# Second layernorm's statistics moved: row sums on VectorE, squared deviations on ScalarE, inverse root by power on GpSimd

A Trainium2 kernel in raw Bass, reviewed for correctness before it was run.

## The reference

~~~python
import numpy as np
import jax
import jax.numpy as jnp
def _softmax(x, axis=-1):
    return jax.nn.softmax(x, axis=axis)
def _gelu(x):
    return jax.nn.gelu(x, approximate=True)
def _silu(x):
    return jax.nn.silu(x)
def _sigmoid(x):
    return jax.nn.sigmoid(x)
def _layernorm(x, axis=-1, eps=1e-05):
    m = jnp.mean(x, axis=axis, keepdims=True)
    v = jnp.var(x, axis=axis, keepdims=True)
    return (x - m) / jnp.sqrt(v + eps)
def _scatter_add(tgt, idx, src, axis=0):
    return tgt.at[idx].add(src)
def _segment_sum(src, seg, n):
    return jax.ops.segment_sum(src, seg, n)
kernel_name = 'mk_metaformer_d1_conv_nchw512_r2_175e06'
def setup_inputs(seed: int=0):
    np.random.seed(seed)
    _w = jnp.asarray
    def _rec_inputs():
        import jax
        import jax.numpy as jnp
        _gk = jax.random.key(seed)
        x = -0.0002928 + 1 * jax.random.normal(jax.random.fold_in(_gk, 1), (2, 256, 32, 32), jnp.float32)
        return x
    x = _rec_inputs()
    def _L0_conv_setup():
        import jax, jax.numpy as jnp
        import numpy as np
        B, C, H, W = (2, 256, 32, 32)
        TC = 128
        def _w(k, o, i):
            return jax.random.normal(k, (o, i), jnp.float32) * (1.0 / np.sqrt(i))
        def _proj(x, w, g, b):
            y = jnp.einsum('oc,bcn->bon', w, x)
            return jax.nn.relu(y * g[None, :, None] + b[None, :, None])
        key = jax.random.key(seed)
        ks = jax.random.split(key, 8)
        ones = lambda n: jnp.ones((n,), jnp.float32)
        zeros = lambda n: jnp.zeros((n,), jnp.float32)
        return {'x': jax.random.normal(ks[0], (B, C, H, W), jnp.float32), 'q_w1': _w(ks[1], TC, C), 'q_g1': ones(TC), 'q_b1': zeros(TC), 'q_w2': _w(ks[2], TC, TC), 'q_g2': ones(TC), 'q_b2': zeros(TC), 'k_w1': _w(ks[3], TC, 2 * C), 'k_g1': ones(TC), 'k_b1': zeros(TC), 'k_w2': _w(ks[4], TC, TC), 'k_g2': ones(TC), 'k_b2': zeros(TC), 'v_w': _w(ks[5], TC, 2 * C), 'v_g': ones(TC), 'v_b': zeros(TC), 'o_w': _w(ks[6], C, TC), 'o_g': ones(C), 'o_b': zeros(C)}
    _L0_conv_all = _L0_conv_setup()
    _L0_conv_in = {k: v for k, v in _L0_conv_all.items() if k in ('q_w1', 'q_g1', 'q_b1', 'q_w2', 'q_g2', 'q_b2', 'k_w1', 'k_g1', 'k_b1', 'k_w2', 'k_g2', 'k_b2', 'v_w', 'v_g', 'v_b', 'o_w', 'o_g', 'o_b')}
    del _L0_conv_all
    def _L0_ffn_setup():
        import jax, jax.numpy as jnp
        import numpy as np
        B, L, D, H, E, K = (8, 4096, 256, 1024, 8, 2)
        SCALE = 0.02
        key = jax.random.key(seed)
        ks = jax.random.split(key, 6)
        return {'x': jax.random.normal(ks[0], (B, L, D), dtype=jnp.float32), 'Wg': jax.random.normal(ks[1], (D, E), dtype=jnp.float32) * SCALE, 'W1': jax.random.normal(ks[2], (E, D, H), dtype=jnp.float32) * SCALE, 'b1': jax.random.normal(ks[3], (E, H), dtype=jnp.float32) * SCALE, 'W2': jax.random.normal(ks[4], (E, H, D), dtype=jnp.float32) * SCALE, 'b2': jax.random.normal(ks[5], (E, D), dtype=jnp.float32) * SCALE}
    _L0_ffn_all = _L0_ffn_setup()
    _L0_ffn_in = {k: v for k, v in _L0_ffn_all.items() if k in ('Wg', 'W1', 'b1', 'W2', 'b2')}
    del _L0_ffn_all
    return {'x': x, 'L0_conv_q_w1': _L0_conv_in['q_w1'], 'L0_conv_q_g1': _L0_conv_in['q_g1'], 'L0_conv_q_b1': _L0_conv_in['q_b1'], 'L0_conv_q_w2': _L0_conv_in['q_w2'], 'L0_conv_q_g2': _L0_conv_in['q_g2'], 'L0_conv_q_b2': _L0_conv_in['q_b2'], 'L0_conv_k_w1': _L0_conv_in['k_w1'], 'L0_conv_k_g1': _L0_conv_in['k_g1'], 'L0_conv_k_b1': _L0_conv_in['k_b1'], 'L0_conv_k_w2': _L0_conv_in['k_w2'], 'L0_conv_k_g2': _L0_conv_in['k_g2'], 'L0_conv_k_b2': _L0_conv_in['k_b2'], 'L0_conv_v_w': _L0_conv_in['v_w'], 'L0_conv_v_g': _L0_conv_in['v_g'], 'L0_conv_v_b': _L0_conv_in['v_b'], 'L0_conv_o_w': _L0_conv_in['o_w'], 'L0_conv_o_g': _L0_conv_in['o_g'], 'L0_conv_o_b': _L0_conv_in['o_b'], 'L0_ffn_Wg': _L0_ffn_in['Wg'], 'L0_ffn_W1': _L0_ffn_in['W1'], 'L0_ffn_b1': _L0_ffn_in['b1'], 'L0_ffn_W2': _L0_ffn_in['W2'], 'L0_ffn_b2': _L0_ffn_in['b2']}
def reference(x, L0_conv_q_w1, L0_conv_q_g1, L0_conv_q_b1, L0_conv_q_w2, L0_conv_q_g2, L0_conv_q_b2, L0_conv_k_w1, L0_conv_k_g1, L0_conv_k_b1, L0_conv_k_w2, L0_conv_k_g2, L0_conv_k_b2, L0_conv_v_w, L0_conv_v_g, L0_conv_v_b, L0_conv_o_w, L0_conv_o_g, L0_conv_o_b, L0_ffn_Wg, L0_ffn_W1, L0_ffn_b1, L0_ffn_W2, L0_ffn_b2):
    import jax
    import jax.numpy as jnp
    def _L0_conv_ref(x, q_w1, q_g1, q_b1, q_w2, q_g2, q_b2, k_w1, k_g1, k_b1, k_w2, k_g2, k_b2, v_w, v_g, v_b, o_w, o_g, o_b):
        import jax, jax.numpy as jnp
        import numpy as np
        B, C, H, W = (2, 256, 32, 32)
        TC = 128
        def _w(k, o, i):
            return jax.random.normal(k, (o, i), jnp.float32) * (1.0 / np.sqrt(i))
        def _proj(x, w, g, b):
            y = jnp.einsum('oc,bcn->bon', w, x)
            return jax.nn.relu(y * g[None, :, None] + b[None, :, None])
        b, c, h, w = x.shape
        n = h * w
        xf = x.reshape(b, c, n)
        g_vec = jnp.mean(jax.nn.softmax(xf, axis=2) * xf, axis=2)
        g_map = jnp.broadcast_to(g_vec[:, :, None], (b, c, n))
        kv_in = jnp.concatenate([g_map, xf], axis=1)
        q = _proj(_proj(xf, q_w1, q_g1, q_b1), q_w2, q_g2, q_b2)
        k = _proj(_proj(kv_in, k_w1, k_g1, k_b1), k_w2, k_g2, k_b2)
        v = _proj(kv_in, v_w, v_g, v_b)
        tc = q.shape[1]
        sim = jnp.einsum('bcn,bcm->bnm', q, k) * tc ** (-0.5)
        attn = jax.nn.softmax(sim, axis=-1)
        ctx = jnp.einsum('bnm,bcm->bcn', attn, v)
        out = _proj(ctx, o_w, o_g, o_b)
        return out.reshape(b, -1, h, w)
    def _L0_ffn_ref(x, Wg, W1, b1, W2, b2):
        import jax, jax.numpy as jnp
        import numpy as np
        B, L, D, H, E, K = (8, 4096, 256, 1024, 8, 2)
        SCALE = 0.02
        b, l, d = x.shape
        xt = x.reshape(-1, d)
        T = xt.shape[0]
        gate = jax.nn.softmax(xt @ Wg, axis=-1)
        topv, topi = jax.lax.top_k(gate, K)
        topv = topv / (jnp.sum(topv, axis=-1, keepdims=True) + 1e-06)
        scores = jnp.zeros((T, E), dtype=xt.dtype).at[jnp.arange(T)[:, None], topi].set(topv)
        out = jnp.zeros_like(xt)
        for e in range(E):
            h = jax.nn.gelu(xt @ W1[e] + b1[e], approximate=False)
            ye = h @ W2[e] + b2[e]
            out = out + ye * scores[:, e:e + 1]
        return out.reshape(b, l, d)
    def _gn(v, G=32, eps=1e-05):
        B_, C_, H_, W_ = v.shape
        g = v.reshape(B_, G, C_ // G, H_, W_)
        m = jnp.mean(g, axis=(2, 3, 4), keepdims=True)
        s = jnp.var(g, axis=(2, 3, 4), keepdims=True)
        return ((g - m) / jnp.sqrt(s + eps)).reshape(v.shape)
    def _ln_c(v, eps=1e-06):
        m = jnp.mean(v, axis=1, keepdims=True)
        s = jnp.var(v, axis=1, keepdims=True)
        return (v - m) / jnp.sqrt(s + eps)
    def _ln_t(v, eps=1e-05):
        m = jnp.mean(v, axis=-1, keepdims=True)
        s = jnp.var(v, axis=-1, keepdims=True)
        return (v - m) / jnp.sqrt(s + eps)
    def _to_tokens(v):
        B_, C_, H_, W_ = v.shape
        return v.reshape(B_, C_, H_ * W_).transpose(0, 2, 1)
    def _from_tokens(t, like):
        B_, C_, H_, W_ = like.shape
        return t.transpose(0, 2, 1).reshape(B_, C_, H_, W_)
    x = x + _L0_conv_ref(_ln_c(x), L0_conv_q_w1, L0_conv_q_g1, L0_conv_q_b1, L0_conv_q_w2, L0_conv_q_g2, L0_conv_q_b2, L0_conv_k_w1, L0_conv_k_g1, L0_conv_k_b1, L0_conv_k_w2, L0_conv_k_g2, L0_conv_k_b2, L0_conv_v_w, L0_conv_v_g, L0_conv_v_b, L0_conv_o_w, L0_conv_o_g, L0_conv_o_b)
    t = _to_tokens(x)
    t = t + _L0_ffn_ref(_ln_t(t), L0_ffn_Wg, L0_ffn_W1, L0_ffn_b1, L0_ffn_W2, L0_ffn_b2)
    x = _from_tokens(t, x)
    return x
_drawn_inputs = setup_inputs
def setup_inputs(seed=0):
    import zlib
    import numpy as np
    out = dict(_drawn_inputs(seed))
    spreads = {'L0_conv_q_g1': (1.0, 0.6),
     'L0_conv_q_b1': (0.0, 0.8),
     'L0_conv_q_g2': (1.0, 0.6),
     'L0_conv_q_b2': (0.0, 0.8),
     'L0_conv_k_g1': (1.0, 0.6),
     'L0_conv_k_b1': (0.0, 0.8),
     'L0_conv_k_g2': (1.0, 0.6),
     'L0_conv_k_b2': (0.0, 0.8),
     'L0_conv_v_g': (1.0, 0.2),
     'L0_conv_v_b': (0.0, 0.1),
     'L0_conv_o_g': (1.0, 0.2),
     'L0_conv_o_b': (0.0, 0.1)}
    factors = {'L0_conv_q_w1': 8.0,
     'L0_conv_q_w2': 8.0,
     'L0_conv_k_w1': 8.0,
     'L0_conv_k_w2': 8.0,
     'L0_conv_v_w': 3.505,
     'L0_ffn_b1': 8.0,
     'L0_ffn_b2': 3.937}
    for name, (base, spread) in spreads.items():
        noise = np.random.default_rng([zlib.crc32(name.encode()), seed]).standard_normal(out[name].shape)
        drawn = base * np.exp(spread * noise) if base else spread * noise
        out[name] = jnp.asarray(drawn.astype(out[name].dtype))
    for name, factor in factors.items():
        out[name] = (out[name] * factor).astype(out[name].dtype)
    return out
~~~

## The kernel before

This version passed the check below.

Parts that the change does not touch are left out, as marked.

~~~python
from contextlib import ExitStack
import concourse.bass as bass
from concourse import mybir
F32 = mybir.dt.float32
F32R = mybir.dt.float32r
I32 = mybir.dt.int32
U32 = mybir.dt.uint32
ALU = mybir.AluOpType
ACT = mybir.ActivationFunctionType
AX = mybir.AxisListType
P = 128
B, C, N = 2, 256, 1024
TC = 128
KC = C // P
TOK = B * N
NBLK = TOK // P
UNIT = 512
UNITS = TOK // UNIT
BLKU = UNIT // P
E, H = 8, 1024
HJ = H // P
MBLK = TOK // P
LEAST = 2
BLOCKS = 2 * TOK // P + LEAST * E
TMAX = BLOCKS // 2
WIDE = 3
TILE = WIDE * P
TILES = TMAX + 3
SLOTS = TILES * WIDE
HALF = NBLK // 2
ROW = C + E
RING = 4
WCOLS = KC * H + HJ * C
PIECE = WCOLS // HJ
SCALE = float(TC) ** -0.5
CHAN_EPS, TOK_EPS, GATE_EPS = 1e-6, 1e-5, 1e-6
def metaformer_kernel(nc, x_tok_d, q1_d, q2_d, k1_d, k2_d, v_d, o_d, aff_d, og_d, ob_d,
                      wg_d, w1_d, b1_d, w2_d, b2_d, out_d):
    ctx = ExitStack()
    with ctx:
        def sb(name, shape, dt=F32, stack=ctx):
            return stack.enter_context(nc.sbuf_tensor(name, shape, dt))
        def sem(name):
            return ctx.enter_context(nc.semaphore(name))
        xs_d = nc.dram_tensor("xn_rows", (TOK, ROW), F32, kind="Internal").ap()
# ... lines 46 to 69 left out
        b1t = sb("b1t", [P, E * HJ])
        x1 = sb("x1", [P, NBLK, C])
        xn2 = sb("xn2", [P, NBLK, ROW])
        w_raw0 = sb("w_raw0", [P, WCOLS])
        with ExitStack() as s:
# ... lines 75 to 116 left out
        with s_y:
            ctx_hi = sb("ctx_hi", [P, UNIT], F32R, s_y)
            ctx_lo = sb("ctx_lo", [P, UNIT], F32R, s_y)
            o_tmp = sb("o_tmp", [P, 2, C], stack=s_y)
            wo_hi = sb("wo_hi", [P, C], F32R, s_y)
            wo_lo = sb("wo_lo", [P, C], F32R, s_y)
            ob = sb("ob", [P, C], stack=s_y)
        s_y2 = ctx.enter_context(ExitStack())
        y_sum = sb("y_sum", [P, WIDE, C], stack=s_y2)
        y_out = sb("y_out", [P, WIDE, C], stack=s_y2)
        xg = sb("xg", [P, WIDE, ROW], stack=s_y2)
        gmax = sb("gmax", [P, B, KC])
        gsum = sb("gsum", [P, B, KC])
        gdot = sb("gdot", [P, B, KC])
        gvec = sb("gvec", [P, B, KC])
        kbias = sb("kbias", [P, B])
        vbias = sb("vbias", [P, B])
        rmax = sb("rmax", [P, NBLK])
        rneg = sb("rneg", [P, NBLK])
        rsum = sb("rsum", [P, NBLK])
        rinv = sb("rinv", [P, NBLK])
        bst = sb("bst", [P, NBLK, 6])
        mv = sb("mv", [P, NBLK, 2])
        rv = sb("rv", [P, NBLK])
        rhv = sb("rhv", [P, NBLK])
        ri0 = sb("ri0", [P, NBLK], I32)
        rstd_i = sb("rstd_i", [P, NBLK], I32)
        rt = sb("rt", [P, NBLK])
        nmean = sb("nmean", [P, NBLK])
        nmr = sb("nmr", [P, NBLK])
        lg = sb("lg", [P, HALF, E])
        low = sb("low", [P, HALF, E + 2])
        gate = sb("gate", [P, HALF, E + 2])
        topp = sb("topp", [P, HALF, 2])
        g1 = sb("g1", [P, HALF])
        g2 = sb("g2", [P, HALF])
        top8 = sb("top8", [P, HALF, E])
        idx8 = sb("idx8", [P, HALF, E], U32)
        idxf = sb("idxf", [P, 2, HALF])
        topg = sb("topg", [P, 2, HALF])
        hot_e = sb("hot_e", [P, 2, HALF, E])
        scored = sb("scored", [P, 2, HALF, E])
        sel = sb("sel", [P, E, HALF])
        incl = sb("incl", [P, E, HALF])
        rank = sb("rank", [P, E, HALF])
        run = [sb(f"run{i}", [P, E]) for i in range(3)]
        blocks_i = sb("blocks_i", [P, 2, E], I32)
        parts_i = sb("parts_i", [P, 3, E], I32)
        parts = sb("parts", [P, 3, E + 1])
        before = sb("before", [P, 2, E + 1])
# ... lines 167 to 173 left out
        flags = sb("flags", [1, E])
        bounds = sb("bounds", [1, 2, E], I32)
        pos3 = sb("pos3", [P, 2, HALF, E])
        posf = sb("posf", [P, 2, HALF])
# ... lines 178 to 180 left out
        slot_t = sb("slot_t", [P, P])
        empty = sb("empty", [P, TILES, WIDE])
        row_in = sb("row_in", [P, TILES, WIDE], U32)
        row_out = sb("row_out", [P, TILES, WIDE], U32)
        idx_in = sb("idx_in", [P, WIDE], U32)
        idx_out = sb("idx_out", [P, WIDE], U32)
        banks = ctx.enter_context(nc.psum_tensor("banks", [P, 8, 512], F32))
        x_loaded = [sem(f"x_loaded{u}") for u in range(UNITS)]
        wq_loaded = sem("wq_loaded")
        conv_loaded = sem("conv_loaded")
        bias_loaded = sem("bias_loaded")
        w_loaded = [sem(f"w_loaded{i}") for i in range(2)]
        consts_made = sem("consts_made")
        ones_made = sem("ones_made")
        pool_step = sem("pool_step")
        newton_step = sem("newton_step")
        guess_ready = sem("guess_ready")
        rq_ready = sem("rq_ready")
        dve_step = sem("dve_step")
        var_ready = sem("var_ready")
        std_ready = sem("std_ready")
        rstd_ready = sem("rstd_ready")
        normed = sem("normed")
        normed_more = sem("normed_more")
        xn_turned = sem("xn_turned")
        xcn_ready = sem("xcn_ready")
        gmax_ready = sem("gmax_ready")
        gexp_ready = sem("gexp_ready")
        gvec_ready = sem("gvec_ready")
        gproj_ready = sem("gproj_ready")
        gbias_ready = sem("gbias_ready")
        proj_ready = sem("proj_ready")
# ... lines 213 to 229 left out
        o_taken = sem("o_taken")
        x1_ready = sem("x1_ready")
        nmr_ready = sem("nmr_ready")
        xn2_ready = sem("xn2_ready")
        xn2_more = sem("xn2_more")
        xt_ready = sem("xt_ready")
# ... lines 236 to 279 left out
        PROJ = ([(kind, b + i) for b in (0, 2) for kind in ("q1", "q2") for i in range(2)]
                + [(kind, b + i) for b in (0, 2) for kind, i in
                   (("k1", 0), ("v", 0), ("k1", 1), ("v", 1), ("k2", 0), ("k2", 1))])
        AT = {item: n for n, item in enumerate(PROJ)}
        GROUPS = NBLK // BLKU
        CTX_BANK = [6, 6, 6, 0]
        O_BANK = [7, 7, 7, 7, 1, 2, 3, 1]
        XT_BANK = [7, 7, 7, 5, 6, 7, 0, 5]
        LG_BANK, RANK_BANK, INV_BANK, TABLE_BANK = (4, 3), (2, 1), 6, 7
        TURN_BANK = [4, 6, 4, 6]
        DVE_NORMS = 2
        POOL_HOTS = 3
        ACT_HOTS = 6
        O_STEP = [9, 10, 14, 15]
# ... lines 294 to 306 left out
        def _(sp):
            def load_rows(u):
                sp.dma_start(x1[:, u * BLKU:(u + 1) * BLKU, :],
                             x_tok_d[u * UNIT:(u + 1) * UNIT, :].rearrange("(p j) c -> p j c", j=BLKU)
                             ).then_inc(x_loaded[u], 16)
# ... lines 312 to 327 left out
            def store_rows(half):
                sp.wait_ge(xn2_ready, (4, 12)[half])
                sp.wait_ge(xn2_more, 4)
                sp.wait_ge(scores_ready, half + 1)
                sp.dma_start(xs_d[half * HALF * P:(half + 1) * HALF * P, :]
                             .rearrange("(u p j) c -> p u (j c)", p=P, j=BLKU),
                             xn2[:, half * HALF:(half + 1) * HALF, :].rearrange("p (u j) c -> p u (j c)", j=BLKU)
                             ).then_inc(xs_stored, 16)
            store_rows(0)
            sp.wait_ge(x1_ready, NBLK)
            sp.dma_start(out_d[0:TOK, :].rearrange("(u p j) c -> p u (j c)", p=P, j=BLKU),
                         x1[:, :, :].rearrange("p (u j) c -> p u (j c)", j=BLKU)).then_inc(x1_stored, 16)
            store_rows(1)
            sp.wait_ge(lg_ready, NBLK // 2)
            load_expert(sp, 1)
            for e in range(2, E):
                sp.wait_ge(w_split, HJ * (e - 1))
                if e == 2:
                    sp.wait_ge(x_gathered, 16 * WIDE)
                load_expert(sp, e)
        @block.gpsimd
        def _(pool):
            pool.memset(ident[:, :], 0.0).then_inc(pool_step, 1)
            pool.memset(below[:, :], -1.0).then_inc(pool_step, 1)
            pool.memset(eps_c[:, :], CHAN_EPS).then_inc(consts_made, 1)
            pool.wait_ge(pool_step, 2)
            pool.affine_select(out=ident[:, :], in_=ident[:, :], compare_op=ALU.not_equal, fill=1.0, base=0,
                               pattern=[[-1, P]], channel_multiplier=1).then_inc(consts_made, 1)
            pool.affine_select(out=below[:, :], in_=below[:, :], compare_op=ALU.is_ge, fill=0.0, base=0,
                               pattern=[[-1, P]], channel_multiplier=1).then_inc(consts_made, 1)
            io = dict(allow_small_or_imprecise_dtypes=True)
            pool.iota(iota_r[:, :], [[1, P]], base=0, channel_multiplier=0, **io).then_inc(consts_made, 1)
            pool.iota(iota_e[:, :], [[1, E]], base=0, channel_multiplier=0, **io).then_inc(consts_made, 1)
            pool.iota(q_i[:, :], [[0, 1]], base=0, channel_multiplier=1).then_inc(consts_made, 1)
            pool.memset(seg[:, :, :], 1.0).then_inc(pool_step, 1)
            pool.memset(seg2[:, :, :], 1.0).then_inc(pool_step, 1)
            pool.memset(own[:, :], 1.0).then_inc(pool_step, 1)
            pool.wait_ge(pool_step, 5)
            pool.memset(seg[:, :, 0:1], 0.0).then_inc(consts_made, 1)
            pool.memset(seg2[:, :, 0:1], 0.0).then_inc(consts_made, 1)
            pool.memset(parts[:, :, 0:1], 0.0).then_inc(consts_made, 1)
# ... lines 369 to 377 left out
                      channel_multiplier=-BLKU, **io).then_inc(consts_made, 1)
            pool.iota(spare_row[:, :, :],
                      [[0, TILES], [P, WIDE]], base=TOK + 1, channel_multiplier=1, **io).then_inc(consts_made, 1)
            def row_norm(u):
                pool.wait_ge(rstd_ready, u + 1)
                for i in range(u * BLKU + DVE_NORMS, (u + 1) * BLKU):
                    pool.tensor_scalar(xn2[:, i, 0:C], x1[:, i, :], mv1[:, i, 0:1], rstd1[:, i:i + 1],
                                       ALU.subtract, ALU.mult).then_inc(normed_more, 1)
            for u in range(UNITS):
                row_norm(u)
            pool.dma_start(out_d[TOK:TOK + TILE, :].rearrange("(i p) c -> p i c", p=P),
                           x1[:, 0:WIDE, :]).then_inc(y_added, 16)
            steps = [0]
            def then(ins):
                steps[0] += 1
                ins.then_inc(newton_step, 1)
                pool.wait_ge(newton_step, steps[0])
            def inverse_std(g):
                c = slice(g * BLKU, (g + 1) * BLKU)
                y = rstd_i[:, c].bitcast(F32)
                pool.wait_ge(guess_ready, g + 1)
                for _ in range(3):
                    then(pool.tensor_tensor(rt[:, c], y, rhv[:, c], ALU.mult))
                    then(pool.tensor_tensor(rt[:, c], rt[:, c], y, ALU.mult))
                    then(pool.tensor_scalar(rt[:, c], rt[:, c], 1.5, None, ALU.add))
                    then(pool.tensor_tensor(y, rt[:, c], y, ALU.mult))
                pool.tensor_tensor(nmr[:, c], nmean[:, c], y, ALU.mult).then_inc(nmr_ready, 1)
            def token_norm(g):
                pool.wait_ge(nmr_ready, g + 1)
                for i in range(g * BLKU + 2, (g + 1) * BLKU):
                    pool.tensor_scalar(xn2[:, i, 0:C], x1[:, i, :], rstd_i[:, i:i + 1].bitcast(F32), nmr[:, i:i + 1],
                                       ALU.mult, ALU.add).then_inc(xn2_more, 1)
            def expert_scores(half):
                pool.wait_ge(norm_ready, half + 1)
                then(pool.tensor_tensor(topg[:, :, :], topp[:, :, :].rearrange("p i k -> p k i"),
                                        g2[:, :].unsqueeze(1).broadcast_to([P, 2, HALF]), ALU.mult))
                then(pool.tensor_tensor(scored[:, :, :, :], hot_e[:, :, :, :],
                                        topg[:, :, :].unsqueeze(3).broadcast_to([P, 2, HALF, E]), ALU.mult))
                pool.tensor_tensor(xn2[:, half * HALF:(half + 1) * HALF, C:], scored[:, 0, :, :], scored[:, 1, :, :],
                                   ALU.add).then_inc(scores_ready, 1)
            def row_hots(half):
                pool.wait_ge(rq_ready, half + 1)
                if half:
                    pool.wait_ge(inv_ready, half)
                for i in range(POOL_HOTS):
                    b = half * HALF + i
                    pool.tensor_scalar(hot_r[:, 0, i, :], iota_r[:, :], rf[:, 0, i:i + 1], token_id[:, b:b + 1],
                                       ALU.is_equal, ALU.mult).then_inc(hot_r_ready, 1)
            for g in range(GROUPS):
                inverse_std(g)
                if g < 2:
                    token_norm(g)
            for half in range(2):
                expert_scores(half)
                row_hots(half)
            def gather(n):
# ... lines 434 to 437 left out
                for i in range(WIDE):
                    pool.indirect_dma_start(xg[:, i, :], None, xs_d,
                                            bass.IndirectOffsetOnAxis(ap=idx_in[:, i:i + 1], axis=0)
                                            ).then_inc(x_gathered, 16)
# ... lines 442 to 460 left out
            def tile(t, e, block, width):
# ... lines 462 to 473 left out
                for i in range(width):
                    pool.indirect_dma_start(out_d, bass.IndirectOffsetOnAxis(ap=idx_out[:, i:i + 1], axis=0),
                                            y_out[:, i, :], None, compute_op=ALU.add).then_inc(y_added, 16)
                move_scores(t + 1)
            for e in range(E):
# ... lines 479 to 492 left out
        def _(act):
            act.wait_ge(consts_made, 14)
            act.activation(warm[:, :], eps_c[:, :], ACT.Sqrt)
            def root(u):
                act.wait_ge(var_ready, BLKU * (u + 1))
                act.activation(rstd1[:, u * BLKU:(u + 1) * BLKU], mv1[:, u * BLKU:(u + 1) * BLKU, 1], ACT.Sqrt,
                               bias=eps_c[:, :]).then_inc(std_ready, 1)
            def channels(u):
                act.wait_ge(xn_turned, u + 1)
                act.activation(x_cn[:, :, u * UNIT:(u + 1) * UNIT], banks[:, TURN_BANK[u]:TURN_BANK[u] + 2, :],
                               ACT.Copy).then_inc(xcn_ready, 1)
            def take(kind, u):
                n = AT[kind, u]
# ... lines 506 to 515 left out
                g = {"q1": 0, "q2": 2, "k1": 4, "k2": 6, "v": 8}[kind]
                bias = {"k1": kbias[:, b:b + 1], "v": vbias[:, b:b + 1]}.get(kind, aff[:, g + 1:g + 2])
                act.activation(dst[:, :], banks[:, n % 4, :], ACT.Relu, bias=bias, scale=aff[:, g:g + 1]
                               ).then_inc(proj_out, 1)
            def vt_high(u):
                act.wait_ge(vt_ready, u + 1)
                act.activation(vt[u // 2][0][:, u % 2 * BLKU:(u % 2 + 1) * BLKU, :],
                               banks[:, 5 + u % 2, :].rearrange("p (i c) -> p i c", i=BLKU), ACT.Copy
                               ).then_inc(vt_hi_done, 1)
            def global_exp(b):
                act.wait_ge(gmax_ready, b + 1)
                for k in range(KC):
                    if b:
                        act.wait_ge(gvec_ready, b)
                    act.activation(expx[k][:, :], x_cn[:, k, b * N:(b + 1) * N],
                                   ACT.Exp, bias=gmax[:, b, k:k + 1], accum_out=gsum[:, b, k:k + 1]
                                   ).then_inc(gexp_ready, 1)
            root(0)
# ... lines 534 to 557 left out
            def exp_row(r):
# ... lines 559 to 561 left out
                act.activation(prob[r % 2][:, :].rearrange("p (h m) -> p h m", h=2),
                               banks[:, 2 * (r % 2):2 * (r % 2) + 2, :], ACT.Exp, bias=rneg[:, r:r + 1], scale=SCALE,
                               accum_out=rsum[:, r:r + 1]).then_inc(exp_done, 1)
            def pt_high(r, h):
                g, i = divmod(r, BLKU)
                act.wait_ge(t_ready, 2 * r + h + 1)
                if g >= 2:
                    act.wait_ge(pv_ready, g - 1)
                act.activation(pt_hi[g % 2][:, 4 * h:4 * h + 4, i * P:(i + 1) * P],
                               banks[:, 4 + h, :].rearrange("p (m n) -> p m n", m=4), ACT.Copy
                               ).then_inc(pt_hi_done, 1)
            act.wait_ge(k_split, UNITS)
            def ctx_high(g):
                act.wait_ge(pv_ready, g + 1)
                if g:
                    act.wait_ge(o_ready, 2 * g)
                act.activation(ctx_hi[:, :], banks[:, CTX_BANK[g], :], ACT.Copy).then_inc(ctx_hi_done, 1)
            def token_norm(g):
                act.wait_ge(nmr_ready, g + 1)
                for i in range(g * BLKU, (g + 1) * BLKU if g >= 2 else g * BLKU + 2):
                    act.activation(xn2[:, i, 0:C], x1[:, i, :], ACT.Identity, bias=nmr[:, i:i + 1],
                                   scale=rstd_i[:, i:i + 1].bitcast(F32)).then_inc(xn2_ready, 1)
            def xt_copy(i):
                act.wait_ge(xt_ready, i + 1)
                act.activation(xt2[:, 2 * i:2 * i + 2, :, :],
                               banks[:, XT_BANK[i], :].rearrange("p (i k n) -> p i k n", i=2, k=KC), ACT.Copy
                               ).then_inc(xt_copied, 1)
            def gate_exp(half):
                act.wait_ge(shifted, 2 * half + 2)
                if half:
                    act.wait_ge(norm_ready, half)
                act.activation(gate[:, :, :], low[:, :, :], ACT.Exp).then_inc(expd, 1)
            def w_high(k):
                act.wait_ge(pv_ready, GROUPS)
                act.wait_ge(w_loaded[0], 32)
                c = slice(k * PIECE, (k + 1) * PIECE)
                act.activation(w_hi[0][:, c], w_raw[0][:, c], ACT.Copy).then_inc(whi_done, 1)
            def row_hots(half):
                act.wait_ge(rq_ready, half + 1)
                if half:
                    act.wait_ge(inv_ready, half)
                def apart_of(i):
                    n = half * ACT_HOTS + i
                    if n >= 2:
                        act.wait_ge(hot_r_more, n - 1)
                    act.activation(apart[:, n % 2, :], iota_r[:, :], ACT.Abs, bias=rf[:, 1, i:i + 1], scale=-1.0
                                   ).then_inc(r_apart, 1)
                def hot_of(i):
                    n, b = half * ACT_HOTS + i, half * HALF + i
                    act.wait_ge(r_apart, n + 1)
                    act.activation(hot_r[:, 1, i, :], apart[:, n % 2, :], ACT.Relu, bias=token_id[:, b:b + 1],
                                   scale=minus_id[:, b:b + 1]).then_inc(hot_r_more, 1)
                apart_of(0)
                for i in range(1, ACT_HOTS):
                    apart_of(i)
                    hot_of(i - 1)
                hot_of(ACT_HOTS - 1)
            for step in range(NBLK + 1):
                if step:
                    pt_high(step - 1, 0)
                    pt_high(step - 1, 1)
                if step < NBLK:
                    exp_row(step)
                if step in (8, 12, 16):
                    ctx_high(step // 4 - 2)
                if step == 12:
                    token_norm(0)
                if step == 13:
                    xt_copy(0)
                    xt_copy(1)
            ctx_high(3)
            token_norm(1)
            xt_copy(2)
            xt_copy(3)
            token_norm(2)
            gate_exp(0)
            xt_copy(4)
            xt_copy(5)
            for k in range(2):
                w_high(k)
            token_norm(3)
            xt_copy(6)
            xt_copy(7)
            w_high(2)
            row_hots(0)
            gate_exp(1)
            for k in range(3, HJ):
                w_high(k)
            row_hots(1)
            act.wait_ge(inv_ready, 2)
            act.activation(slot_t[:, :], banks[:, INV_BANK, 0:P], ACT.Copy).then_inc(inv_taken, 1)
            act.activation(warm[:, :], eps_c[:, :], ACT.Gelu)
            def x_high(n):
                act.wait_ge(xg_turned, n + 1)
                act.activation(x_hi[:, :, :], banks[:, 6:8, 0:TILE], ACT.Copy
                               ).then_inc(xhi_done, 1)
            def tile(t, e, width, split):
                w = width * P
                for j in range(HJ):
                    act.wait_ge(l1_ready, t * HJ + (j + 1))
                    act.wait_ge(h_split, t * HJ + (j + 1))
                    bias = b1t[:, e * HJ + j:e * HJ + j + 1]
                    act.activation(h_raw[j % RING][:, 0:w], banks[:, j % RING, 0:w], ACT.Gelu, bias=bias)
                    act.wait_ge(l2_done, t * HJ + (j + 1))
                    act.activation(h_hi[:, j, 0:w], banks[:, j % RING, 0:w], ACT.Gelu, bias=bias
                                   ).then_inc(gelu_done, 1)
                    if split and e + 1 < E:
                        if j == 0:
                            act.wait_ge(w_loaded[(e + 1) % 2], 32 * ((e + 1) // 2 + 1))
                            act.wait_ge(l2_done, t * HJ + HJ)
                        c = slice(j * PIECE, (j + 1) * PIECE)
                        if j == HJ - 1:
                            x_high(t + 1)
                        act.activation(w_hi[(e + 1) % 2][:, c], w_raw[(e + 1) % 2][:, c], ACT.Copy
                                       ).then_inc(whi_done, 1)
                if not (split and e + 1 < E):
# ... lines 678 to 695 left out
        def _(dve):
            steps = [0]
            def then(ins):
                steps[0] += 1
                ins.then_inc(dve_step, 1)
                dve.wait_ge(dve_step, steps[0])
            dve.memset(ones[:, :], 1.0).then_inc(ones_made, 1)
            dve.wait_ge(consts_made, 14)
            then(dve.tensor_scalar(k_i[:, 0:1], q_i[:, :], MBLK - 1, None, ALU.bitwise_and))
            then(dve.tensor_scalar(k_i[:, 1:2], k_i[:, 0:1], 1, None, ALU.logical_shift_right))
            then(dve.tensor_copy(k_f[:, :], k_i[:, :]))
            then(dve.tensor_tensor(k_col[:, :], k_f[:, 0:1], k_f[:, 1:2], ALU.add))
            dve.tensor_scalar(k_one[:, :], k_f[:, 0:1], 1.0, None, ALU.add).then_inc(dve_step, 1)
            steps[0] += 1
            then(dve.tensor_scalar(k_move[:, :], k_col[:, :], -1.0, 2.0, ALU.mult, ALU.add))
            def row_stats(u):
                dve.wait_ge(x_loaded[u], 16)
                for i in range(u * BLKU, (u + 1) * BLKU):
                    dve.bn_stats(bst1[:, i, :], x1[:, i, :]).then_inc(dve_step, 1)
                steps[0] += BLKU
                for n, i in enumerate(range(u * BLKU, (u + 1) * BLKU)):
                    dve.wait_ge(dve_step, steps[0] - BLKU + n + 1)
                    dve.bn_aggr(mv1[:, i, :], bst1[:, i, :]).then_inc(var_ready, 1)
            def row_norm(u):
                c = rstd1[:, u * BLKU:(u + 1) * BLKU]
# ... lines 721 to 726 left out
            def global_max(b):
                dve.wait_ge(xcn_ready, 2 * b + 2)
                then(dve.tensor_reduce(gmax[:, b, :], x_cn[:, :, b * N:(b + 1) * N], AX.X, ALU.max))
                dve.tensor_scalar(gmax[:, b, :], gmax[:, b, :], -1.0, None, ALU.mult).then_inc(gmax_ready, 1)
            def global_vector(b):
                dve.wait_ge(gexp_ready, KC * (b + 1))
                for k in range(KC):
                    e = expx[k][:, :]
                    then(dve.scalar_tensor_tensor(e, e, 1.0 / N, x_cn[:, k, b * N:(b + 1) * N],
                                                  ALU.mult, ALU.mult, accum_out=gdot[:, b, k:k + 1]))
                then(dve.reciprocal(gsum[:, b, :], gsum[:, b, :]))
                dve.tensor_tensor(gvec[:, b, :], gdot[:, b, :], gsum[:, b, :], ALU.mult).then_inc(gvec_ready, 1)
            def global_bias(b):
                dve.wait_ge(gproj_ready, b + 1)
                dve.tensor_scalar(kbias[:, b:b + 1], banks[:, 4, 2 * b:2 * b + 1], aff[:, 4:5], aff[:, 5:6],
                                  ALU.mult, ALU.add).then_inc(dve_step, 1)
                dve.tensor_scalar(vbias[:, b:b + 1], banks[:, 4, 2 * b + 1:2 * b + 2], aff[:, 8:9], aff[:, 9:10],
                                  ALU.mult, ALU.add).then_inc(gbias_ready, 1)
                steps[0] += 1
            def split(kind, u, raw, done):
                hi, lo = qk[u // 2][0:2] if kind == "q2" else qk[u // 2][2:4]
                dve.wait_ge(proj_out, AT[kind, u] + 1)
                c = slice(u % 2 * UNIT, (u % 2 + 1) * UNIT)
                then(dve.tensor_copy(hi[:, c], raw[u % 2][:, :]))
                dve.tensor_tensor(lo[:, c], raw[u % 2][:, :], hi[:, c].bitcast(F32), ALU.subtract).then_inc(done, 1)
            def vt_low(u):
                dve.wait_ge(vt_hi_done, u + 1)
                c = slice(u % 2 * BLKU, (u % 2 + 1) * BLKU)
                hi, lo = vt[u // 2]
                dve.tensor_tensor(lo[:, c, :], banks[:, 5 + u % 2, :].rearrange("p (i c) -> p i c", i=BLKU),
                                  hi[:, c, :].bitcast(F32), ALU.subtract).then_inc(vt_split, 1)
            def row_max(r):
                dve.wait_ge(s_ready, r + 1)
                then(dve.tensor_reduce(rmax[:, r:r + 1], banks[:, 2 * (r % 2):2 * (r % 2) + 2, :], AX.XY, ALU.max))
                dve.tensor_scalar(rneg[:, r:r + 1], rmax[:, r:r + 1], -SCALE, None, ALU.mult).then_inc(rmax_ready, 1)
            for u in range(UNITS):
                row_stats(u)
# ... lines 764 to 789 left out
            def out_taken(n):
# ... lines 791 to 793 left out
                    then(dve.reciprocal(rinv[:, g * BLKU:(g + 1) * BLKU], rsum[:, g * BLKU:(g + 1) * BLKU]))
                dve.wait_ge(o_ready, n + 1)
                for i in range(2):
                    k = 2 * n + i
                    ins = dve.scalar_tensor_tensor(o_tmp[:, i, :], banks[:, O_BANK[n], i * C:(i + 1) * C],
                                                   rinv[:, k:k + 1], ob[:, :], ALU.mult, ALU.add)
                    if i == 0:
                        ins.then_inc(dve_step, 1)
                        steps[0] += 1
                    else:
                        ins.then_inc(o_taken, 1)
            def out_rows(n):
                dve.wait_ge(o_taken, n + 1)
                dve.wait_ge(dve_step, steps[0])
                for k in (2 * n, 2 * n + 1):
                    dve.scalar_tensor_tensor(x1[:, k, :], o_tmp[:, k % 2, :], 0.0, x1[:, k, :], ALU.max, ALU.add
                                             ).then_inc(x1_ready, 1)
                for k in (2 * n, 2 * n + 1):
                    dve.wait_ge(x1_ready, k + 1)
                    dve.bn_stats(bst[:, k, :], x1[:, k, :]).then_inc(dve_step, 1)
                steps[0] += 2
                dve.wait_ge(dve_step, steps[0])
                for k in (2 * n, 2 * n + 1):
                    dve.bn_aggr(mv[:, k, :], bst[:, k, :]).then_inc(dve_step, 1)
                steps[0] += 2
                if n % 2:
                    dve.wait_ge(dve_step, steps[0])
                    guess_std(n // 2)
            def guess_std(g):
                c = slice(g * BLKU, (g + 1) * BLKU)
                dve.tensor_scalar(nmean[:, c], mv[:, c, 0], -1.0, None, ALU.mult).then_inc(dve_step, 1)
                steps[0] += 1
                then(dve.tensor_scalar(rv[:, c], mv[:, c, 1], TOK_EPS, None, ALU.add))
                dve.tensor_scalar(rhv[:, c], rv[:, c], -0.5, None, ALU.mult).then_inc(dve_step, 1)
                steps[0] += 1
                then(dve.tensor_scalar(ri0[:, c], rv[:, c].bitcast(I32), 1, None, ALU.logical_shift_right))
                dve.tensor_scalar(rstd_i[:, c], ri0[:, c], -1.0, float(0x5F3759DF), ALU.mult, ALU.add
                                  ).then_inc(guess_ready, 1)
            spread = [P, HALF, E]
            spread2 = [P, 2, HALF, E]
            def route_gates(half):
                dve.wait_ge(lg_ready, HALF // 2 * (half + 1))
                if half:
                    dve.wait_ge(scores_ready, half)
                then(dve.tensor_copy(lg[:, :, :], banks[:, LG_BANK[half], 0:HALF * E]
                                     .rearrange("p (i e) -> p i e", e=E)))
                for i in range(HALF):
                    dve.max(top8[:, i, :], lg[:, i, :]).then_inc(dve_step, 1)
                steps[0] += HALF
                dve.wait_ge(dve_step, steps[0])
                top = top8[:, :, 0:1]
                dve.tensor_tensor(low[:, :, 0:E], lg[:, :, :], top.broadcast_to(spread), ALU.subtract
                                  ).then_inc(shifted, 1)
                dve.tensor_tensor(low[:, :, E:], top8[:, :, 0:2], top.broadcast_to([P, HALF, 2]), ALU.subtract
                                  ).then_inc(shifted, 1)
                for i in range(HALF):
                    dve.max_index(idx8[:, i, :], top8[:, i, :], lg[:, i, :]).then_inc(dve_step, 1)
                steps[0] += HALF
                dve.wait_ge(dve_step, steps[0])
                then(dve.tensor_copy(idxf[:, :, :], idx8[:, :, 0:2].rearrange("p i k -> p k i")))
                then(dve.tensor_tensor(hot_e[:, :, :, :], iota_e[:, :].unsqueeze(1).unsqueeze(1).broadcast_to(spread2),
# ... lines 855 to 864 left out
            def route_ranks(half):
# ... lines 866 to 873 left out
                then(dve.tensor_tensor(incl[:, :, :], incl[:, :, :], run[half][:, :].unsqueeze(2)
                                       .broadcast_to([P, E, HALF]), ALU.add))
                dve.tensor_copy(run[half + 1][:, :], incl[:, :, HALF - 1]).then_inc(dve_step, 1)
                steps[0] += 1
                dve.tensor_tensor(rank[:, :, :], incl[:, :, :], bank[:, 0:E * HALF].rearrange("p (e i) -> p e i", e=E),
                                  ALU.add).then_inc(rank_taken, 1)
# ... lines 880 to 884 left out
                then(dve.tensor_scalar(qf[:, :, :], posf[:, :, :], 1.0 / P, (1.0 - P) / (2.0 * P), ALU.mult, ALU.add))
                then(dve.tensor_scalar(qf[:, :, :], qf[:, :, :], float(3 * 2 ** 22), None, ALU.add))
                then(dve.tensor_scalar(qf[:, :, :], qf[:, :, :], float(-3 * 2 ** 22), None, ALU.add))
                dve.scalar_tensor_tensor(rf[:, :, :], qf[:, :, :], float(-P), posf[:, :, :], ALU.mult, ALU.add
                                         ).then_inc(rq_ready, 1)
            def column_hots(half, k):
# ... lines 891 to 894 left out
            REST = [(0, i) for i in range(POOL_HOTS, HALF)] + [(1, i) for i in range(ACT_HOTS, HALF)]
# ... lines 896 to 908 left out
            def meanwhile(ins, n):
                steps[0] += 1
                ins.then_inc(dve_step, 1)
                if n < len(REST):
                    row_hot(1, n)
                dve.wait_ge(dve_step, steps[0])
            dve.wait_ge(y_added, 16)
            def context_low(g):
# ... lines 917 to 948 left out
            dve.tensor_scalar(parts_i[:, 0, :], parts_i[:, 2, :], 1, None, ALU.logical_shift_right
                              ).then_inc(dve_step, 1)
            steps[0] += 1
            meanwhile(dve.tensor_scalar(parts_i[:, 1, :], parts_i[:, 2, :], 1, None, ALU.bitwise_and), 5)
# ... lines 953 to 957 left out
            dve.scalar_tensor_tensor(scrap[:, 0, :], before[:, 0, 0:E], float(WIDE), own[:, :], ALU.mult, ALU.mult,
                                     accum_out=col_a[:, :]).then_inc(dve_step, 1)
            steps[0] += 1
            meanwhile(dve.tensor_tensor(odd_m[:, :], parts[:, 1, 1:], parts[:, 2, 1:], ALU.mult), 8)
# ... lines 962 to 975 left out
            table = banks[:, TABLE_BANK, 0:SLOTS].rearrange("p (t w) -> p t w", w=WIDE)
            dve.tensor_scalar(row_in[:, :, :], table, -1.0, 0.0, ALU.add, ALU.max).then_inc(slots_ready, 1)
            then(dve.scalar_tensor_tensor(empty[:, :, :], table, 0.0, spare_row[:, :, :], ALU.is_equal, ALU.mult))
            dve.scalar_tensor_tensor(row_out[:, :, :], table, -1.0, empty[:, :, :], ALU.add, ALU.add
# ... lines 980 to 998 left out
            def tile(t, e, width, split, prior):
# ... lines 1000 to 1021 left out
                ins.then_inc(y_taken, 1)
            dve.memset(y_sum[:, 2, :], 0.0).then_inc(dve_step, 1)
            steps[0] += 1
            dve.wait_ge(dve_step, steps[0])
            dve.sem_inc(h_split, RING)
            dve.sem_inc(y_taken, 1)
# ... lines 1028 to 1044 left out
        def _(pe):
# ... lines 1046 to 1181 left out
            def turn_tokens(i):
                if i in (1, 3):
                    pe.wait_ge(xn2_more, i + 1)
                else:
                    pe.wait_ge(xn2_ready, {0: 2, 2: 4}.get(i, 2 * i - 2))
                if i in (0, 2):
                    pe.wait_ge(o_taken, i + 2)
# ... lines 1189 to 1220 left out
            FIRST = [(0, i) for i in range(HALF)]
            SECOND = [(1, i) for i in range(HALF)]
            SOONEST = [(0, 3), (0, 4), (0, 0), (1, 0), (1, 1), (1, 2), (1, 3), (0, 1), (0, 5), (0, 6), (0, 7),
# ... lines 1224 to 1367 left out
def kernel(**inputs):
# ... lines 1369 to 1385 left out
    args = [nc.dram_tensor(k, v.shape, mybir.dt.from_np(v.dtype), kind="ExternalInput").ap()
            for k, v in arrays.items()]
    out = nc.dram_tensor("out_rows", (TOK + TILE, C), F32, kind="ExternalOutput").ap()
# ... lines 1389 to 1392 left out
~~~

## The change

The token layernorm after the attention block no longer uses bn_stats, bn_aggr and a bit-trick guess with three Newton rounds. VectorE takes each row's sum as the accumulator output of the residual add. ScalarE forms the negated mean and sums squared deviations with a Square activation that uses xn2 as scratch, and GpSimd raises the variance plus eps to the power -0.5. This shortens the VectorE and GpSimd chains before `token_norm`, so `token_norm(3)` also moves ahead of the first weight copies.

~~~diff
--- before.py
+++ after.py
@@ -134,15 +134,12 @@
         rmax = sb("rmax", [P, NBLK])
         rneg = sb("rneg", [P, NBLK])
         rsum = sb("rsum", [P, NBLK])
         rinv = sb("rinv", [P, NBLK])
-        bst = sb("bst", [P, NBLK, 6])
-        mv = sb("mv", [P, NBLK, 2])
-        rv = sb("rv", [P, NBLK])
-        rhv = sb("rhv", [P, NBLK])
-        ri0 = sb("ri0", [P, NBLK], I32)
-        rstd_i = sb("rstd_i", [P, NBLK], I32)
-        rt = sb("rt", [P, NBLK])
+        x_total = sb("x_total", [P, NBLK])
+        x_square = sb("x_square", [P, NBLK])
+        rstd2 = sb("rstd2", [P, NBLK])
+        half_neg = sb("half_neg", [P, BLKU])
         nmean = sb("nmean", [P, NBLK])
         nmr = sb("nmr", [P, NBLK])
         lg = sb("lg", [P, HALF, E])
         low = sb("low", [P, HALF, E + 2])
@@ -192,10 +189,12 @@
         w_loaded = [sem(f"w_loaded{i}") for i in range(2)]
         consts_made = sem("consts_made")
         ones_made = sem("ones_made")
         pool_step = sem("pool_step")
-        newton_step = sem("newton_step")
-        guess_ready = sem("guess_ready")
+        score_step = sem("score_step")
+        half_made = sem("half_made")
+        mean_ready = sem("mean_ready")
+        square_ready = sem("square_ready")
         rq_ready = sem("rq_ready")
         dve_step = sem("dve_step")
         var_ready = sem("var_ready")
         std_ready = sem("std_ready")
@@ -349,8 +348,9 @@
         def _(pool):
             pool.memset(ident[:, :], 0.0).then_inc(pool_step, 1)
             pool.memset(below[:, :], -1.0).then_inc(pool_step, 1)
             pool.memset(eps_c[:, :], CHAN_EPS).then_inc(consts_made, 1)
+            pool.memset(half_neg[:, :], -0.5).then_inc(half_made, 1)
             pool.wait_ge(pool_step, 2)
             pool.affine_select(out=ident[:, :], in_=ident[:, :], compare_op=ALU.not_equal, fill=1.0, base=0,
                                pattern=[[-1, P]], channel_multiplier=1).then_inc(consts_made, 1)
             pool.affine_select(out=below[:, :], in_=below[:, :], compare_op=ALU.is_ge, fill=0.0, base=0,
@@ -389,24 +389,21 @@
                            x1[:, 0:WIDE, :]).then_inc(y_added, 16)
             steps = [0]
             def then(ins):
                 steps[0] += 1
-                ins.then_inc(newton_step, 1)
-                pool.wait_ge(newton_step, steps[0])
+                ins.then_inc(score_step, 1)
+                pool.wait_ge(score_step, steps[0])
+            pool.wait_ge(half_made, 1)
             def inverse_std(g):
                 c = slice(g * BLKU, (g + 1) * BLKU)
-                y = rstd_i[:, c].bitcast(F32)
-                pool.wait_ge(guess_ready, g + 1)
-                for _ in range(3):
-                    then(pool.tensor_tensor(rt[:, c], y, rhv[:, c], ALU.mult))
-                    then(pool.tensor_tensor(rt[:, c], rt[:, c], y, ALU.mult))
-                    then(pool.tensor_scalar(rt[:, c], rt[:, c], 1.5, None, ALU.add))
-                    then(pool.tensor_tensor(y, rt[:, c], y, ALU.mult))
-                pool.tensor_tensor(nmr[:, c], nmean[:, c], y, ALU.mult).then_inc(nmr_ready, 1)
+                pool.wait_ge(square_ready, BLKU * (g + 1))
+                then(pool.tensor_scalar(rstd2[:, c], x_square[:, c], 1.0 / C, TOK_EPS, ALU.mult, ALU.add))
+                then(pool.tensor_tensor(rstd2[:, c], rstd2[:, c], half_neg[:, :], ALU.pow))
+                pool.tensor_tensor(nmr[:, c], nmean[:, c], rstd2[:, c], ALU.mult).then_inc(nmr_ready, 1)
             def token_norm(g):
                 pool.wait_ge(nmr_ready, g + 1)
                 for i in range(g * BLKU + 2, (g + 1) * BLKU):
-                    pool.tensor_scalar(xn2[:, i, 0:C], x1[:, i, :], rstd_i[:, i:i + 1].bitcast(F32), nmr[:, i:i + 1],
+                    pool.tensor_scalar(xn2[:, i, 0:C], x1[:, i, :], rstd2[:, i:i + 1], nmr[:, i:i + 1],
                                        ALU.mult, ALU.add).then_inc(xn2_more, 1)
             def expert_scores(half):
                 pool.wait_ge(norm_ready, half + 1)
                 then(pool.tensor_tensor(topg[:, :, :], topp[:, :, :].rearrange("p i k -> p k i"),
@@ -575,13 +572,21 @@
                 act.wait_ge(pv_ready, g + 1)
                 if g:
                     act.wait_ge(o_ready, 2 * g)
                 act.activation(ctx_hi[:, :], banks[:, CTX_BANK[g], :], ACT.Copy).then_inc(ctx_hi_done, 1)
+            def squares(n):
+                act.wait_ge(x1_ready, 2 * n + 2)
+                act.activation(nmean[:, 2 * n:2 * n + 2], x_total[:, 2 * n:2 * n + 2], ACT.Copy, scale=-1.0 / C
+                               ).then_inc(mean_ready, 1)
+                act.wait_ge(mean_ready, n + 1)
+                for k in (2 * n, 2 * n + 1):
+                    act.activation(xn2[:, k, 0:C], x1[:, k, :], ACT.Square, bias=nmean[:, k:k + 1],
+                                   accum_out=x_square[:, k:k + 1]).then_inc(square_ready, 1)
             def token_norm(g):
                 act.wait_ge(nmr_ready, g + 1)
                 for i in range(g * BLKU, (g + 1) * BLKU if g >= 2 else g * BLKU + 2):
                     act.activation(xn2[:, i, 0:C], x1[:, i, :], ACT.Identity, bias=nmr[:, i:i + 1],
-                                   scale=rstd_i[:, i:i + 1].bitcast(F32)).then_inc(xn2_ready, 1)
+                                   scale=rstd2[:, i:i + 1]).then_inc(xn2_ready, 1)
             def xt_copy(i):
                 act.wait_ge(xt_ready, i + 1)
                 act.activation(xt2[:, 2 * i:2 * i + 2, :, :],
                                banks[:, XT_BANK[i], :].rearrange("p (i k n) -> p i k n", i=2, k=KC), ACT.Copy
@@ -621,26 +626,33 @@
                     pt_high(step - 1, 0)
                     pt_high(step - 1, 1)
                 if step < NBLK:
                     exp_row(step)
+                if step - 1 in O_STEP[:3]:
+                    squares(O_STEP.index(step - 1))
                 if step in (8, 12, 16):
                     ctx_high(step // 4 - 2)
                 if step == 12:
                     token_norm(0)
                 if step == 13:
                     xt_copy(0)
                     xt_copy(1)
+            squares(3)
+            squares(4)
             ctx_high(3)
             token_norm(1)
+            squares(5)
             xt_copy(2)
             xt_copy(3)
             token_norm(2)
+            squares(6)
+            squares(7)
             gate_exp(0)
             xt_copy(4)
             xt_copy(5)
+            token_norm(3)
             for k in range(2):
                 w_high(k)
-            token_norm(3)
             xt_copy(6)
             xt_copy(7)
             w_high(2)
             row_hots(0)
@@ -805,31 +817,10 @@
             def out_rows(n):
                 dve.wait_ge(o_taken, n + 1)
                 dve.wait_ge(dve_step, steps[0])
                 for k in (2 * n, 2 * n + 1):
-                    dve.scalar_tensor_tensor(x1[:, k, :], o_tmp[:, k % 2, :], 0.0, x1[:, k, :], ALU.max, ALU.add
-                                             ).then_inc(x1_ready, 1)
-                for k in (2 * n, 2 * n + 1):
-                    dve.wait_ge(x1_ready, k + 1)
-                    dve.bn_stats(bst[:, k, :], x1[:, k, :]).then_inc(dve_step, 1)
-                steps[0] += 2
-                dve.wait_ge(dve_step, steps[0])
-                for k in (2 * n, 2 * n + 1):
-                    dve.bn_aggr(mv[:, k, :], bst[:, k, :]).then_inc(dve_step, 1)
-                steps[0] += 2
-                if n % 2:
-                    dve.wait_ge(dve_step, steps[0])
-                    guess_std(n // 2)
-            def guess_std(g):
-                c = slice(g * BLKU, (g + 1) * BLKU)
-                dve.tensor_scalar(nmean[:, c], mv[:, c, 0], -1.0, None, ALU.mult).then_inc(dve_step, 1)
-                steps[0] += 1
-                then(dve.tensor_scalar(rv[:, c], mv[:, c, 1], TOK_EPS, None, ALU.add))
-                dve.tensor_scalar(rhv[:, c], rv[:, c], -0.5, None, ALU.mult).then_inc(dve_step, 1)
-                steps[0] += 1
-                then(dve.tensor_scalar(ri0[:, c], rv[:, c].bitcast(I32), 1, None, ALU.logical_shift_right))
-                dve.tensor_scalar(rstd_i[:, c], ri0[:, c], -1.0, float(0x5F3759DF), ALU.mult, ALU.add
-                                  ).then_inc(guess_ready, 1)
+                    dve.scalar_tensor_tensor(x1[:, k, :], o_tmp[:, k % 2, :], 0.0, x1[:, k, :], ALU.max, ALU.add,
+                                             accum_out=x_total[:, k:k + 1]).then_inc(x1_ready, 1)
             spread = [P, HALF, E]
             spread2 = [P, 2, HALF, E]
             def route_gates(half):
                 dve.wait_ge(lg_ready, HALF // 2 * (half + 1))
~~~

## The check

The check is the build for the chip, then a run in the instruction-level simulator with its race detector on. The run must end, and the outputs must be finite and agree with the reference within bounds. The ways it can end:

A. it passes
B. a data race: two accesses to the same memory (SBUF, PSUM or DRAM) that nothing orders, a PSUM bank conflict among them
C. a semaphore race: a wait that different increments can meet, or an increment or clear that is not ordered with a wait and can change what the wait sees
D. deadlock or hang: instructions wait on each other for ever, whether the build finds the cycle, the simulator stops, or the run times out
E. NaN or inf turns up in an output or on the way
F. wrong values: finite, but they differ from the reference by more than the check allows
G. a read of memory that was never written or still holds another tile's data, or an access out of bounds
H. the build refuses the kernel: no space, an operand or instruction that the hardware rules do not allow, or a check of the builder such as low-precision accumulation
I. the chip stops the program with an error

## The review, before the run

**Statistics chain.** VectorE writes `x1` and `x_total`, then increments `x1_ready`. `squares(n)` waits `x1_ready, 2 * n + 2`, which is exactly the two increments per `out_rows`. `nmean` is written and read back on ScalarE behind `mean_ready, n + 1`, one increment per call, with calls in order 0 to 7. Each call adds 2 to `square_ready`, and Pool waits `BLKU * (g + 1)`: 4, 8, 12, 16, total 16. Pool's three operations are chained by `score_step`. `rstd2` and `nmr` reach ScalarE through `nmr_ready`. Safe.

**xn2 as scratch.** Square overwrites `xn2[:, k, 0:C]`.
- The earlier reader is the PE turn of the first norm, and ScalarE passed `xn_turned, u + 1` in `channels`.
- The later writers, `token_norm` on Pool and ScalarE, both wait for `nmr_ready`, which follows all four squares of the group.
- `xn2_ready` still totals 12 and `xn2_more` 4, so `turn_tokens` and `store_rows` see the final rows.
- The score columns `C:` are disjoint.

**Deadlock.**
- `O_STEP[:3]` gives squares 0, 1, 2 at steps 10, 11, 15, each after that step's `exp_row`. `token_norm(0)` at step 12 needs squares 0 and 1, both issued.
- `squares(4)` stands before `ctx_high(3)`. It needs VectorE's `out_rows(4)`, hence `o_ready` 5, while `ctx_high(3)` already needs `o_ready` 6. This closes into a cycle only if VectorE runs `context_low(3)` before `out_rows(4)`. That order is hidden.
- `squares(7)` before `gate_exp(0)` needs `out_rows(7)` ahead of the part of `route_gates(0)` that uses the exponentials. Pool's order, with all `inverse_std` before `expert_scores(0)`, agrees with that.
- Moving `token_norm(3)` earlier is safe, because it depends only on squares 0 to 7 and Pool.

**o_tmp reuse: least trusted.** The old `out_rows` waited `dve.wait_ge(x1_ready, k + 1)` before bn_stats. That also proved that the reads of `o_tmp` had ended before `out_taken(n + 1)` wrote it again. The wait is gone.
- Inside the attention loop, the `then` in `row_max` probably lies between.
- For even n + 1, the `then(dve.reciprocal(...))` covers it.
- In the tail, `out_rows(6)` followed by `out_taken(7)` may have only `o_ready, 8` between, which does not imply `x1_ready` 14.

What remains is a write after read on one in-order engine. The Trainium skill's VectorE page measures stale same-engine reads after writes and says the next unheld operation may start early. It reports no harm in the opposite direction. The kernel does guard one such reuse, `act.wait_ge(hot_r_more, n - 1)` for `apart`, so a strict detector could object here.

**Aliased memory.** `xg`, `y_sum` and `y_out` appear to share space with `ob`, `ctx_hi` and `o_tmp` respectively. Pool used to pass `guess_ready` 4. It now passes `square_ready` 16, which follows `x1_ready` 16, so the ordering is kept.

**Counters.** Every removed `dve_step` increment takes its `steps[0]` addition with it. `half_neg` uses its own `half_made`, so `consts_made` stays at 14.

**Operands and build.** Pool's `tensor_tensor` with `ALU.pow` is new. Passing the exponent as a tensor suggests a form chosen to be accepted. All operands are SBUF fp32. Space shrinks: 208 fp32 columns leave and 52 arrive. Semaphores grow by two.

**Numerics.** `scalar_tensor_tensor` with `accum_out` already yields sums for `gdot` and `col_a`, where the second operation is mult, so the accumulator adds. Two-pass variance in fp32 is sound, and the power's base is at least 1e-5, so no NaN arises. ScalarE Copy with scale -1/256 is exact. Expert choice could flip only on near ties.

**Uninitialised reads.** `x_total`, `nmean`, `x_square` and `rstd2` are each written for the column range before it is read.

Chances: A 0.54, B 0.22, C 0.02, D 0.10, E 0.01, F 0.03, G 0.01, H 0.06, I 0.01.

Forecast: A

## The result

The version failed with a data race.

~~~text
RaceCondition: Single-core race (core 0)
WRITE(o_tmp) without proper synchronization with prior op READ(o_tmp) which is DVE instruction #135, but this WRITE is only synchronized with DVE instructions through #133.
Prior Instruction I-4720 : DVE TensorScalarPtr wait:S[dve_step]>=55 out=[dt.float32@x1_set:[[4096, 128], [1, 256]], dt.float32@x_total_set:[[16, 128], [1, 1]]] in=[dt.float32@o_tmp_set:[[512, 128], [1, 256]], 0, dt.float32@x1_set:[[4096, 128], [1, 256]]] op0=AluOpType.max reverse0=False op1=AluOpType.add reverse1=False apply_transpose=False is_tensor_scalar_addr=False is_scalar_tensor_tensor=True is_tensor_tensor_scan=False negate_second_output=False  update:S[x1_ready]++1
Current Instruction I-4727 : DVE TensorScalarPtr wait:S[o_ready]>=2 out=[dt.float32@o_tmp_set:[[512, 128], [1, 256]]] in=[dt.float32@banks_set+3584:[[4096, 128], [1, 256]], dt.float32@rinv_set+2:[[16, 128], [1, 1]], dt.float32@ob_set:[[256, 128], [1, 256]]] op0=AluOpType.mult reverse0=False op1=AluOpType.add reverse1=False apply_transpose=False is_tensor_scalar_addr=False is_scalar_tensor_tensor=True is_tensor_tensor_scan=False negate_second_output=False  update:S[dve_step]++1
~~~

## The repair

A later version passed the same check. Against the failing version:

~~~diff
--- before.py
+++ after.py
@@ -801,18 +801,20 @@
                                   ALU.subtract).then_inc(pt_split, 1)
             def out_taken(n):
                 g = n // 2
                 if n % 2 == 0:
                     dve.wait_ge(exp_done, BLKU * (g + 1))
                     then(dve.reciprocal(rinv[:, g * BLKU:(g + 1) * BLKU], rsum[:, g * BLKU:(g + 1) * BLKU]))
                 dve.wait_ge(o_ready, n + 1)
                 for i in range(2):
                     k = 2 * n + i
+                    if n:
+                        dve.wait_ge(x1_ready, k - 1)
                     ins = dve.scalar_tensor_tensor(o_tmp[:, i, :], banks[:, O_BANK[n], i * C:(i + 1) * C],
                                                    rinv[:, k:k + 1], ob[:, :], ALU.mult, ALU.add)
                     if i == 0:
                         ins.then_inc(dve_step, 1)
                         steps[0] += 1
                     else:
                         ins.then_inc(o_taken, 1)
             def out_rows(n):
                 dve.wait_ge(o_taken, n + 1)
~~~

## Why

**The fault.** `o_tmp` has two slots, and consecutive calls reuse them. `out_taken(n)` writes slot `i` for row `k = 2 * n + i`. `out_rows(n)` reads it back as `o_tmp[:, k % 2, :]`, and `out_taken(n + 1)` writes the same slot again. Reader and second writer both run on VectorE.

Before the change, `out_rows` went on from the two residual adds to `dve.wait_ge(x1_ready, k + 1)`, because bn_stats needed the new `x1` rows. That wait had a second effect. Once `x1_ready` reached `2 * n + 2`, both reads of `o_tmp` had finished, so the next `out_taken` could write.

The change deletes the bn_stats and bn_aggr calls of `out_rows` and all of `guess_std`, and this wait goes with them. After it, `out_rows` ends with two instructions that increment `x1_ready`, and nothing in it waits on VectorE for them. They add nothing to `dve_step` either.

**The message, counted out.**
- The current instruction waits `o_ready>=2`, so `n + 1 = 2` and `n = 1`.
- It reads `banks_set+3584`, which is 7 * 512: bank 7 from column 0. This is `O_BANK[1]` with `i = 0`.
- It reads `rinv_set+2`, so `k = 2`. It writes `o_tmp` at offset 0. This is the first write of `out_taken(1)`.
- The prior instruction reads `o_tmp` at offset 0 and writes `x1` and `x_total` at offset 0, so it is row `k = 0` of `out_rows(0)`.

The trip `n = 1` is odd, so the `exp_done` wait and the `then(dve.reciprocal(...))` are skipped. The only wait shown before the write is `dve.wait_ge(o_ready, n + 1)`, on a counter that no VectorE instruction shown increments. The detector therefore reports VectorE ordered with itself only through #133, while the reader is #135.

**The repair.** The single added wait, `if n: dve.wait_ge(x1_ready, k - 1)`, restores the ordering. The last reader of slot `i` is row `k - 2`. Rows increment `x1_ready` once each, in order, on one engine, so that row's increment makes the count `k - 1`. For `k = 2` the wait is for 1 (row 0), and for `k = 3` it is for 2 (row 1). The condition `if n` leaves out the first call, which has no earlier reader.

This is a real ordering: the write starts only after the read's completion increment. It does not merely silence the check. It is finer than the lost wait, since slot 0 waits only for its own reader. On even `n` the reciprocal's `then` is itself a VectorE completion wait placed after the rows, so the new wait looks redundant there; a version with the wait on odd trips only was not run.

The repair touches nothing else. The later version passed the same check with the new statistics chain (accumulator sums, Square, `ALU.pow`), the moved `token_norm(3)` and the `squares` placement unchanged. The residual add that now carries the accumulator is the reader in the message, but its read of `o_tmp` was there before the change, and none of those lines had to change to mend the fault.

**Not settled.** The lines that call `out_taken` and `out_rows` are left out, so #133 cannot be named. The message shows one finding. The same gap should exist for slot 1 and could exist on the later odd trips; those were not reported separately.

## On a chip

Harm on a chip looks unlikely but is not shown either way. By the code, both accesses are on VectorE and row 1's residual add stands between them; the Trainium skill's VectorE page measures stale same-engine reads after writes, gone with one intervening VectorE operation, but gives no measurement for a write after a read. That page also says an operation that is not held may start early, so the missing wait leaves the order without a guarantee.

## The review in hindsight

The review found the right buffer, the right deleted wait and the right kind of pair, a read in `out_rows` and the next write in `out_taken`, and named the place as least trusted, yet forecast A.

Two steps failed. The first is "Inside the attention loop, the `then` in `row_max` probably lies between." The call order is in lines left out, so this could not be checked, but it was used to move suspicion to the tail. The race came at the first reuse, `out_taken(1)`. The review already held that the reciprocal's `then` covers even trips, and the body of `out_taken`, printed in full in the repair, shows that odd trips skip it and wait on nothing but `o_ready`. So nothing inside `out_taken` closed any odd trip, not just the last.

The second is treating "a write after read on one in-order engine" as probably tolerated. The review itself cited `act.wait_ge(hot_r_more, n - 1)`, which orders a ScalarE write of `apart` after a ScalarE read of the same slot. A kernel that already guards this kind of reuse on one engine is evidence that the check demands it. With no line closing the suspicion, the letter should have been B.

Its findings on the semaphore counts, the `xn2` scratch use and `ALU.pow` stand: the repaired version passed with them unchanged.

## What to carry to other kernels

When a change deletes a computation, list the waits that go with it and ask what else each one ordered; a wait placed for a read after write may also have been the only guard on a buffer's reuse. For a small rotating buffer written and read on one engine, find the completion wait between the last read and the next write, separately for each branch or parity of the trip. The race detector asked for that wait here even though both instructions were on VectorE.
